# A change to a kernel

A Trainium2 kernel in raw Bass. Each change is traced through the code before it is run; then its result is given, and at the end why.

## The inputs

From the reference program:

~~~python
kernel_name = 'mk_gnn_resnorm_d2_gnn_r64_2502b6'
~~~

The reference program's inputs, by name, type and shape:

~~~text
x: float32 [100000, 64]
src: int32 [25000]
dst: int32 [25000]
edge_attr_32: float32 [25000, 32]
L1_gnn_W_m1: float32 [160, 80]
L1_gnn_b_m1: float32 [80]
L1_gnn_W_m2: float32 [80, 64]
L1_gnn_b_m2: float32 [64]
L1_gnn_W_c1: float32 [128, 96]
L1_gnn_b_c1: float32 [96]
L1_gnn_W_c2: float32 [96, 64]
L1_gnn_b_c2: float32 [64]
~~~

## The kernel

This version passes the check below. Parts that the changes do not touch are left out, as marked.

~~~python
from contextlib import ExitStack
import concourse.bass as bass
from concourse import mybir
from concourse.alu_op_type import AluOpType as ALU
F32 = mybir.dt.float32
F16 = mybir.dt.float16
BF16 = mybir.dt.bfloat16
I32 = mybir.dt.int32
ACT = mybir.ActivationFunctionType
AX = mybir.AxisListType
P = 128
N, D = 100000, 64
E, DE = 25000, 32
HM, HC = 80, 96
EPS = 1e-5
J = 16
NCH = P * J
CH = -(-N // NCH)
LASTP = (N - (CH - 1) * NCH) // J
TILES = 196
TPC = 4
ECH = TILES // TPC
EP = TILES * P
ROWS = TILES // 2
RE = 2 * P
OFF = 1 << 17
SEG = 8
# ... lines 28 to 33 stand in the diff
    def __init__(self, unroll, turn, slot):
        self.unroll, self.turn, self.slot = unroll, turn, slot
        self.n = turn * unroll + slot
    def back(self, k):
        turns, slot = divmod(self.slot - k, self.unroll)
        return Chunk(self.unroll, self.turn + turns, slot)
# ... lines 40 to 45 left out
    def real(self):
        return not isinstance(self.n, int) or 0 <= self.n < CH
    def after(self, k):
        return not isinstance(self.n, int) or self.n >= k
def run_chunks(eng, body, unroll, peel, skew, ahead=0):
    for n in range(peel):
        body(Chunk(unroll, n // unroll, n % unroll))
    last = (CH - 1 - ahead) // unroll
    with eng.Fori(peel // unroll, last) as turn:
        for slot in range(unroll):
            body(Chunk(unroll, turn, slot))
    for n in range(last * unroll, CH + skew):
        body(Chunk(unroll, n // unroll, n % unroll))
def build(nc, x, src, dst, edge_attr, w_m1, b_m1, w_m2, b_m2, w_c1, b_c1, w_c2, b_c2, out):
    with ExitStack() as ctx:
        def sb(name, shape, dt=F32):
            return ctx.enter_context(nc.sbuf_tensor(name, shape, dt))
        def sem(name):
            return ctx.enter_context(nc.semaphore(name))
        x1t = nc.dram_tensor("x1t", (N, D), F32).ap()
        dinv_t = nc.dram_tensor("dinv_t", (CH * NCH, 1), F32).ap()
# ... lines 67 to 72 left out
        x_all = sb("x_all", [P, ECH * 2 * EF])
        keys = x_all[:, 0:EP]
        d_all = sb("d_all", [P, ECH * 2 * TPC])
        x_in = sb("x_in", [P, 4, FREE])
        xT = sb("xT", [P, 2, FREE])
        cT = sb("cT", [P, 2 * FREE])
        zT = sb("zT", [P, 2, FREE])
        sq = sb("sq", [P, 2, FREE])
        outb = sb("outb", [P, 2, FREE])
        dinv = sb("dinv", [P, CH * J])
        eps_a = sb("eps_a", [P, CH * J])
        dsum = sb("dsum", [P, 3, J])
        dvar = sb("dvar", [P, 2 * J])
# ... lines 86 to 92 stand in the diff
        fsum = sb("fsum", [D, 2, EC])
        v_e = sb("v_e", [P, TPC, D])
        ag_e = sb("ag_e", [P, TPC, D])
        t_e = sb("t_e", [P, TPC, D])
        vc_e = sb("vc_e", [P, 2, TPC, D])
        sm = sb("sm", [P, 64])
        idx = sb("idx", [P, ECH, 16], I32)
        istage = sb("istage", [P, 5, 2, 2 * TPC], I32)
        same_prev = sb("same_prev", [P, TILES])
        same_next = sb("same_next", [P, TILES])
# ... lines 103 to 108 stand in the diff
        centre = sb("centre", [P, P])
        ident_b = sb("ident_b", [P, P], BF16)
        flip_b = sb("flip_b", [P, P], BF16)
        ones_b = sb("ones_b", [P, P], BF16)
        ones_f = sb("ones_f", [P, 1])
        iota_p = sb("iota_p", [P, P], F16)
# ... lines 115 to 124 left out
        rows = zT[:, :, :].rearrange("p a b -> p (a b)").rearrange("p (n e) -> p n e", e=RE)[0:ROWS]
        rwin = xT[0:ROWS, 0, 0:RE + 2].bitcast(I32)
        rsrc = xT[0:ROWS, 0, 260:260 + RE].bitcast(I32)
        rtmp = xT[0:ROWS, 0, 520:520 + RE].bitcast(I32)
        rsorted = xT[0:ROWS, 1, 0:RE].bitcast(I32)
        rtm2 = cT[0:ROWS, 0:RE].bitcast(I32)
        usum = sm[0:ROWS, 0:1]
# ... lines 132 to 138 stand in the diff
        dst_ef = cT[:, 456:456 + TILES]
        pos_f = cT[:, 656:656 + TILES]
        pos_i = cT[:, 1420:1420 + TILES].bitcast(I32)
        lower = sq[:, 0, 0:P]
        eq_t = sq[:, 0, P:2 * P]
        seg_n = sm[:, 8:8 + SEG + 1]
# ... lines 145 to 150 stand in the diff
        mask_m = halves(x_in[:, 3, :]) + halves(outb[:, 1, :])
        eattr = sq[:, 1, 0:2 * TPC * DE].rearrange("p (s t f) -> p s t f", s=2, t=TPC)
        eT = halves(xT[0:DE, 0, :])
        mT = halves(xT[0:D, 1, :])
        hT = cT[0:HM, EC:2 * EC]
        c2T = cT[0:HC + 1, 0:EC]
        comb_e = [zT[:, 0, s * EF:(s + 1) * EF].rearrange("p (t f) -> p t f", f=D) for s in range(2)]
        zc_e = [zT[:, 1, s * EF:(s + 1) * EF].rearrange("p (t f) -> p t f", f=D) for s in range(2)]
        sq_e = sq[:, 0, 0:EF].rearrange("p (t f) -> p t f", f=D)
        out_e = [outb[:, 0, s * EF:(s + 1) * EF] for s in range(2)]
        ps = ctx.enter_context(nc.psum_tensor("ps", [P, 8, 512], F32))
# ... lines 162 to 169 stand in the diff
        ps_u = ps[0:1, 7, 508:509]
        s_zeros = sem("s_zeros")
        s_guard = sem("s_guard")
        s_hfill = sem("s_hfill")
# ... lines 174 to 196 left out
        s_ri = sem("s_ri")
        s_iT = sem("s_iT")
        s_idx = sem("s_idx")
# ... lines 200 to 208 left out
        g_ia = sem("g_ia")
        g_x = [sem(f"g_x{i}") for i in range(2)]
        g_xk = [sem(f"g_xk{i}") for i in range(2)]
        g_ib = sem("g_ib")
        g_d = [sem(f"g_d{i}") for i in range(2)]
        g_dk = [sem(f"g_dk{i}") for i in range(2)]
# ... lines 215 to 217 left out
        d_sq1 = sem("d_sq1")
# ... lines 219 to 221 left out
        d_pow = sem("d_pow")
        d_x1 = sem("d_x1")
# ... lines 224 to 231 left out
        d_z = sem("d_z")
# ... lines 233 to 236 left out
        q_w = sem("q_w")
        q_wT = sem("q_wT")
        q_mask = sem("q_mask")
        q_f = sem("q_f")
        q_fT = sem("q_fT")
        q_v = sem("q_v")
        q_sq = sem("q_sq")
# ... lines 244 to 250 stand in the diff
        r_start = sem("r_start")
        r_is = sem("r_is")
        r_io = sem("r_io")
# ... lines 254 to 273 left out
        r_pow = sem("r_pow")
# ... lines 275 to 278 left out
        col3 = lambda a: a.rearrange("p (a b) -> p a b", b=D)
        wide = lambda a, n, f: a.unsqueeze(2).to_broadcast([a.shape[0], n, f])
# ... lines 281 to 284 left out
        def settled(eng):
            eng.sem_inc(s_settled, 1)
        @block.sync
        def _(sp):
# ... lines 289 to 322 left out
                sp.dma_start(dst_ap, src_ap).then_inc(s_weights, 16)
            def keep_x(c):
                sp.wait_ge(g_x[c.slot], 128 * (c.turn + 1))
# ... lines 326 to 336 stand in the diff
                    settled(sp)
                sp.dma_start(gx[:, c.slot, 0:EF], x_all[:, bass.ds(c.n * (2 * EF) + EF, EF)]
                             ).then_inc(q_ks[c.slot], 16)
            run_chunks(sp, keep_x, 2, 2, 0)
# ... lines 341 to 353 left out
        def _(act):
            def load(c):
                src_ap, parts = x_chunk(c.n, x)
                act.dma_start(x_in[0:parts, c.slot, :], src_ap).then_inc(d_x[c.slot], 16)
# ... lines 358 to 360 left out
            act.activation(zT[:, 1, 0:CH * J], zT[:, 0, 0:CH * J], ACT.Sqrt).then_inc(s_root, 1)
            act.wait_ge(s_dinv, 1)
            act.dma_start(dinv_t.rearrange("(c p j) a -> p c (j a)", p=P, j=J),
# ... lines 364 to 370 stand in the diff
                    dst_ap, parts = x_chunk(n.n, x1t)
                    act.dma_start(dst_ap, x_in[0:parts, n.slot, :]).then_inc(d_st1[n.slot], 16)
                if o.real():
                    act.wait_ge(d_out, o.n + 1)
                    dst_ap, parts = x_chunk(o.n, out)
                    act.dma_start(dst_ap, outb[0:parts, o.two, :]).then_inc(d_st[o.two], 16)
                if nxt.real() and nxt.after(4):
                    act.wait_ge(d_st1[nxt.slot], 16 * nxt.turn)
                    act.wait_ge(d_T, 2 * (nxt.n - 3))
                    load(nxt)
                if n.real():
# ... lines 382 to 385 left out
                    for i in range(2):
                        act.wait_ge(d_T, 2 * n.n + i + 1)
                        act.activation(xT[:, s, i * 512:(i + 1) * 512], ps_xT[:, i, :], ACT.Copy).then_inc(d_Ts, 1)
                if g.real():
# ... lines 390 to 392 left out
                    act.activation(sq[:, 1, :], ps_z[g.two], ACT.Square).then_inc(d_sq2, 1)
                for q in range(4):
# ... lines 395 to 401 left out
                    if q == 1 and c.real():
# ... lines 403 to 405 left out
                        act.activation(sq[:, 0, :], x_in[:, c.slot, :], ACT.Square).then_inc(d_sq1, 1)
                if n.real():
                    act.wait_ge(d_o, n.n + 1)
                    if n.after(2):
# ... lines 410 to 429 stand in the diff
                b, m, g, h = c.back(1), c.back(2), c.back(3), c.back(4)
                if c.real():
                    k = (CH - 1) - c.n
                    if c.after(2):
                        act.wait_ge(r_tm, c.n - 1)
                    act.activation(m_in[:, c.two, :, D:P],
                                   x_all[:, bass.ds(k * (2 * EF) + EF, EF)].rearrange("p (t f) -> p t f", f=D),
                                   ACT.Copy).then_inc(r_md, 1)
                if m.real():
# ... lines 439 to 441 left out
                    act.activation(hT, ps[0:HM, 3, :], ACT.Gelu, bias=bm1[:, 0:1]).then_inc(r_hg, 1)
# ... lines 443 to 475 left out
        def _(pe):
# ... lines 477 to 481 left out
            for a in range(2):
                for h in range(2):
                    mm = pe.transpose(ps_i[:, 4, a, h, :], rows[:, 6 + a, h * P:(h + 1) * P],
                                      ident[0:ROWS, 0:ROWS])
            mm.then_inc(s_iT, 1)
            def hist_tile(turn, slot, first, last):
                pe.wait_ge(s_onehot, 2 * (4 * turn + slot + 1))
                for b in range(2):
                    half = CH * J // 2
                    mm = pe.matmul(hist[:, b, :], ha[slot], hb[slot][:, b * half:(b + 1) * half],
                                   start=first, stop=last)
                mm.then_inc(s_hist, 1)
            for slot in range(4):
                hist_tile(0, slot, slot == 0, False)
# ... lines 496 to 504 stand in the diff
            mm.then_inc(s_iT, 1)
            pe.wait_ge(s_idx, 3)
            pe.matmul(ps_flip, flip[:, :], sq[:, 0, 0:TILES], start=True, stop=True).then_inc(s_iT, 1)
            with pe.Fori(EARLY, TILES // 4 - 1) as turn:
# ... lines 509 to 514 left out
            def dense(c):
                n, b = c.back(2), c.back(3)
                if n.real():
                    s = n.two
                    pe.wait_ge(d_x1, n.n + 1)
                    if n.after(1):
                        pe.wait_ge(d_og, n.n)
                    for i in range(2):
                        for k in range(4 * i, 4 * i + 4):
                            mm = pe.transpose(ps_xT[:, i, (k % 4) * P:(k % 4 + 1) * P],
# ... lines 525 to 534 left out
                    for q in range(4):
                        i, half = divmod(q, 2)
                        pe.wait_ge(d_cg, 4 * n.n + q + 1)
                        mm = pe.matmul(ps[half * D:(half + 1) * D, i, :], wc2[0:HC, :],
                                       cT[0:HC, half * FREE + i * 512:half * FREE + (i + 1) * 512],
                                       start=True, stop=True)
                    mm.then_inc(d_o, 1)
                if b.real():
# ... lines 543 to 546 left out
                    for k in range(J // 2):
                        mm = pe.matmul(ps_z[s][:, k * P:(k + 1) * P], zT[:, s, k * P:(k + 1) * P], centre[:, :],
                                       start=True, stop=True)
                    mm.then_inc(d_z, 1)
# ... lines 551 to 578 stand in the diff
                b, m, g = c.back(1), c.back(2), c.back(3)
                if m.real():
                    pe.wait_ge(r_xs, 3 * (m.n + 1))
# ... lines 582 to 585 left out
                    pe.matmul(ps[0:HM, 3, :], wme[:, :], eT[m.two], start=False, stop=True).then_inc(r_h, 1)
                if g.real():
# ... lines 588 to 590 left out
                    pe.matmul(ps[0:HC, 5, :], wc1[:, :], xin[g.slot], start=True, stop=True).then_inc(r_c, 1)
# ... lines 592 to 596 left out
                if b.real():
# ... lines 598 to 610 left out
                    for t in range(TPC):
                        u = TPC - 1 - t
                        mm = pe.matmul(ps[0:DE, 2, t * P:(t + 1) * P], eattr[:, b.two, u, :], flip[:, :],
                                       start=True, stop=True)
                    mm.then_inc(r_tm, 1)
                if g.real():
# ... lines 617 to 619 left out
                    for t in range(TPC):
                        pe.matmul(ps[:, 6 + g.two, t * D:(t + 1) * D], c2T[:, t * P:(t + 1) * P], wc2[:, :],
                                  start=True, stop=True)
                        mm = pe.matmul(ps[:, 6 + g.two, EF + t * D:EF + (t + 1) * D], xin[g.slot][D:P, t * P:(t + 1) * P],
                                       ident[D:P, D:P], start=True, stop=True)
                    mm.then_inc(r_o, 1)
            run_chunks(pe, messages, 4, 8, 3)
        @block.vector
        def _(dve):
            def then(ins, sem_, value):
                ins.then_inc(sem_, 1)
                dve.wait_ge(sem_, value)
            def newton(y, v, tmp, sem_, base):
                then(dve.scalar_tensor_tensor(tmp, y, -0.5, y, ALU.mult, ALU.mult), sem_, base + 1)
                then(dve.tensor_tensor(tmp, tmp, v, ALU.mult), sem_, base + 2)
                then(dve.scalar_tensor_tensor(y, tmp, 1.5, y, ALU.add, ALU.mult), sem_, base + 3)
            def rsqrt_step(k, y, v, tmp, sem_, base):
                if k > 1:
                    dve.wait_ge(sem_, base + k - 1)
                yi = y.bitcast(I32)
                if k == 1:
# ... lines 641 to 652 stand in the diff
            dve.memset(sort_i[0:1, 1:2], 2 * OFF).then_inc(s_guard, 1)
            dve.memset(sort_s, OFF).then_inc(s_guard, 1)
            dve.memset(rsrc, OFF).then_inc(s_hfill, 1)
            dve.memset(ones_b[:, :], 1.0).then_inc(s_ones, 1)
            dve.memset(ones_f[:, :], 1.0).then_inc(s_ones, 1)
            dve.memset(dvar[:, :], 1.0).then_inc(s_ones, 1)
# ... lines 659 to 662 left out
            dve.tensor_tensor(rows[:, 0, :], rwin[:, 1:RE + 1], rwin[:, 2:RE + 2], ALU.is_gt).then_inc(s_rank, 1)
            dve.wait_ge(s_rank, 1)
            dve.tensor_reduce(usum, rows[:, 0, :], AX.X, ALU.add).then_inc(s_ucount, 1)
            dve.wait_ge(s_hsrc, 32)
            dve.tensor_scalar(rtmp, rsrc, 4, P - 1, ALU.arith_shift_right, ALU.bitwise_and).then_inc(s_rank, 1)
            dve.tensor_scalar(rtm2, rsrc, J - 1, None, ALU.bitwise_and).then_inc(s_rank, 1)
# ... lines 669 to 716 left out
            here, prev, nxt = rwin[:, 1:RE + 1], rwin[:, 0:RE], rwin[:, 2:RE + 2]
            dve.tensor_copy(rows[:, 0, :], rsorted)
            dve.tensor_scalar(rows[:, 1, :], here, float(N - 1), None, ALU.min)
            then(dve.tensor_tensor(rows[:, 4, :], here, prev, ALU.is_equal), s_ri, 1)
            then(dve.tensor_tensor(rows[:, 5, :], here, nxt, ALU.is_equal), s_ri, 2)
            dve.scalar_tensor_tensor(rows[:, 2, :], rows[:, 5, :], float(OFF), here, ALU.mult, ALU.add
# ... lines 723 to 728 stand in the diff
            dve.tensor_copy(qh(sq[:, 0, 0:TILES]), by_tile(3)).then_inc(s_idx, 1)
            four = idx[:, :, :].rearrange("p (k2 x) (a i) -> p k2 x a i", x=1, i=TPC)
            for a in range(3):
                for h in range(2):
                    dve.tensor_copy(
                        four[:, :, 0, a, h::2],
# ... lines 735 to 741 stand in the diff
            with dve.Fori(EARLY, TILES // 4) as turn:
                for slot in range(4):
                    onehots(turn, slot, True)
            deg, root = zT[:, 0, 0:CH * J], zT[:, 1, 0:CH * J]
            dve.wait_ge(s_hist, TILES)
            dve.tensor_scalar(deg.rearrange("p (a b) -> p a b", a=2), hist, 1.0, None, ALU.add).then_inc(s_deg, 1)
# ... lines 748 to 757 left out
            dve.memset(cT[HC:HC + 1, 0:EC], 1.0).then_inc(s_biasrow, 1)
            dve.wait_ge(s_consts, 4)
            dve.tensor_tensor(centre[:, :], centre[:, :], ident[:, :], ALU.add).then_inc(s_centre, 1)
            def dense(c):
                a, b, g, h = c.back(1), c.back(3), c.back(4), c.back(5)
                chain = a.real() or h.real()
# ... lines 764 to 770 stand in the diff
                                             ALU.mult, ALU.add).then_inc(d_v1, 1)
                if h.real():
                    dve.wait_ge(d_s2, h.n + 1)
                    dve.tensor_scalar(dvar[:, J:2 * J], dsum[:, 2, :], 1.0 / D, EPS, ALU.mult, ALU.add
                                      ).then_inc(d_v2, 1)
                if c.real():
                    dve.wait_ge(d_x[c.slot], 16 * (c.turn + 1))
                    x3 = col3(x_in[:, c.slot, :])
                    dve.tensor_reduce(dsum[:, 0, :], x3, AX.X, ALU.add).then_inc(d_m, 1)
# ... lines 780 to 784 left out
                if c.real():
                    dve.wait_ge(d_m, 2 * c.n + 1)
                    dve.tensor_scalar(dsum[:, 0, :], dsum[:, 0, :], 1.0 / D, None, ALU.mult).then_inc(d_m, 1)
# ... lines 788 to 794 left out
                if c.real():
                    dve.wait_ge(d_m, 2 * (c.n + 1))
                    dve.tensor_tensor(x3, x3, wide(dsum[:, 0, :], J, D), ALU.subtract).then_inc(d_xc, 1)
                root_step(4)
                root_step(5)
# ... lines 800 to 815 stand in the diff
                    dve.tensor_tensor(col3(outb[:, s, :]), col3(ps_z[s]), wide(rstd[:, J:2 * J], J, D), ALU.mult
                                      ).then_inc(d_out, 1)
                if c.real():
                    dve.wait_ge(d_sq1, c.n + 1)
                    dve.tensor_reduce(dsum[:, 1, :], col3(sq[:, 0, :]), AX.X, ALU.add).then_inc(d_s1, 1)
            run_chunks(dve, dense, 4, 8, 5)
# ... lines 822 to 827 stand in the diff
                    ins = dve.tensor_scalar(mask_rhs[:, c.two, t, :], eye[:, :], same[:, bass.ds(k * TPC + u, 1)],
# ... lines 829 to 874 stand in the diff
                    if b.after(2):
                        dve.wait_ge(q_fT, b.n - 1)
                    if b.after(1):
                        dve.wait_ge(q_f, b.n)
                        carry = fsum[:, 1 - b.slot, EC - 1:EC]
                    else:
# ... lines 881 to 916 stand in the diff
                b, g, h, l = c.back(1), c.back(3), c.back(4), c.back(5)
                k = (CH - 1) - c.n
                rstd = erstd[:, l.two * TPC:(l.two + 1) * TPC]
                q = 4 * h.n
# ... lines 921 to 927 stand in the diff
                    dve.wait_ge(r_h, g.n + 1)
                    if g.after(1):
                        dve.wait_ge(r_box, g.n)
                        carry = xin[g.back(1).slot][0:D, EC - 1:EC]
                    else:
                        carry = 0.0
                    dve.tensor_tensor_scan(xin[g.slot][0:D, :], mask_m[g.slot][0:D, :], mT[g.two], carry,
                                           ALU.mult, ALU.add).then_inc(r_box, 1)
                if l.real():
                    dve.wait_ge(r_s, l.n + 1)
                    dve.tensor_scalar(evar, esum, 1.0 / D, EPS, ALU.mult, ALU.add).then_inc(r_var, 1)
                if h.real():
# ... lines 940 to 942 left out
                    dve.scalar_tensor_tensor(z, tile4(ps[:, 6 + h.two, EF:2 * EF]), 2.0, comb_e[h.two],
                                             ALU.mult, ALU.add).then_inc(r_z, 1)
# ... lines 945 to 963 left out
                if h.real():
                    dve.wait_ge(r_z, q + 3)
                    dve.tensor_tensor(z, z, wide(sm[:, 8:12], TPC, D), ALU.subtract).then_inc(r_z, 1)
                root_step(7)
                root_step(8)
                if b.real():
# ... lines 970 to 973 left out
                    if b.after(1):
                        dve.wait_ge(r_xd, b.n)
                        carry = xin[b.back(1).slot][D:P, EC - 1:EC]
                    else:
                        carry = 0.0
# ... lines 979 to 988 stand in the diff
                                      ).then_inc(r_out, 1)
                if h.real():
                    dve.wait_ge(r_sq, h.n + 1)
                    dve.tensor_reduce(esum, sq_e, AX.X, ALU.add).then_inc(r_s, 1)
            run_chunks(dve, messages, 4, 8, 5)
        @block.gpsimd
        def _(pool):
            pool.memset(ident[:, :], 1.0).then_inc(s_stage, 1)
# ... lines 997 to 1014 left out
            with pool.If(unsorted == 1):
# ... lines 1016 to 1025 left out
                with pool.Fori(0, TILES) as t:
                    pool.dma_start(sort_s, srcs[bass.ds(t * P, P), :]).then_inc(s_tile, 16)
                    pool.dma_start(sort_e, attrs[bass.ds(t * P, P), :]).then_inc(s_tile, 16)
                    pool.tensor_copy(sort_i[:, 0:1], pos_i[:, bass.ds(t, 1)]).then_inc(s_stage, 1)
                    pool.tensor_copy(sort_i[:, 1:2], dst_e[:, bass.ds(t, 1)]).then_inc(s_stage, 1)
                    pool.wait_ge(s_tile, 32 * (t + 1))
                    pool.wait_ge(s_stage, 3 + 2 * (t + 1))
                    at = bass.IndirectOffsetOnAxis(ap=sort_i[:, 0:1], axis=0)
                    settled(pool)
                    pool.indirect_dma_start(src_perm, at, sort_s, None).then_inc(s_perm, 16)
                    pool.indirect_dma_start(dst_perm, at, sort_i[:, 1:2], None).then_inc(s_perm, 16)
                    pool.indirect_dma_start(attr_perm, at, sort_e, None).then_inc(s_perm, 16)
                    pool.wait_ge(s_perm, 16 + 48 * (t + 1))
                pool.dma_start(srcs, src_perm).then_inc(s_back, 16)
                pool.dma_start(dsts[GUARD, :], dst_perm).then_inc(s_back, 16)
# ... lines 1041 to 1069 stand in the diff
            stage(2, zero, 2 * TPC, TPC, q_ic)
            run_chunks(pool, gather_x, 2, 2, 0, ahead=1)
            pool.wait_ge(s_dt, 16)
            run_chunks(pool, gather_d, 2, 2, 0, ahead=1)
            for i in range(4):
                pool.wait_ge(d_st1[i], 16 * ((CH - 1 - i) // 4 + 1))
            def scatter_x1(c):
                nxt, prev = c.back(-1), c.back(1)
                pool.wait_ge(q_ic, c.n + 1)
                pool.wait_ge(q_ks[c.slot], 16 * (c.turn + 1))
                settled(pool)
                for t in range(TPC):
                    if t == TPC - 1 and nxt.real():
                        if c.after(1):
                            pool.wait_ge(q_sc[prev.slot], 64 * (prev.turn + 1))
# ... lines 1085 to 1102 left out
            def messages(c):
                l = c.back(5)
                if c.real():
                    nxt, prev = c.back(-1), c.back(1)
# ... lines 1107 to 1118 left out
                if l.real():
                    nxt, prev = l.back(-1), l.back(1)
# ... lines 1121 to 1154 left out
~~~

## The check

Each version is built for the chip and then run in the instruction-level simulator with its race detector on. The run must end, and the outputs must be finite and agree with the reference within bounds. A version can fail by a data race, a semaphore race, a deadlock, NaN or inf, wrong values, a read of memory that it has not written, or a refusal by the build. The simulator fills memory that was never written with NaN and refuses most reads of bytes that still belong to an earlier tile.

## Change 1, to the kernel above

~~~diff
--- before.py
+++ after.py
@@ -28,6 +28,11 @@
 FREE = J * D
 EF = TPC * D
 EC = TPC * P
+RS = 9
+LOOK = 2
+KB = 112
+NB = CH * J // KB
+GD = 2 * TPC - LOOK
 EARLY = 3
 assert CH == ECH and LASTP * J == N - (CH - 1) * NCH
 class Chunk:
@@ -86,7 +91,7 @@
         drstd = sb("drstd", [P, 2, 2 * J])
         dnw = sb("dnw", [P, 2 * J])
         gx = sb("gx", [P, 2, 2 * EF])
-        gdv = sb("gdv", [P, 2, 2 * TPC])
+        gdv = sb("gdv", [P, 2, GD])
         w_x = sb("w_x", [P, 2, TPC, D])
         mask_rhs = sb("mask_rhs", [P, 2, TPC, P], BF16)
         mask = sb("mask", [P, EC])
@@ -103,6 +108,10 @@
         is_last = sb("is_last", [P, TILES])
         hp = sb("hp", [P, TILES])
         hcol = sb("hcol", [P, TILES])
+        lp = sb("lp", [P, TILES])
+        lcol = sb("lcol", [P, TILES])
+        iota_cf = sb("iota_cf", [P, CH * J], F16)
+        elast = sb("elast", [P, 2, TPC])
         flag = sb("flag", [1, 1], I32)
         ident = sb("ident", [P, P])
         flip = sb("flip", [P, P])
@@ -132,7 +141,7 @@
         hist_b = outb[:, :, :].rearrange("p a b -> p (a b)").bitcast(BF16)
         hb = [hist_b[:, i * CH * J:(i + 1) * CH * J] for i in range(4)]
         ha = [hist_b[:, 4 * CH * J + i * P:4 * CH * J + (i + 1) * P] for i in range(4)]
-        iota_c = cT[:, 1024:1024 + CH * J // 2].bitcast(F16)
+        iota_c = iota_cf[:, :]
         zeros = mask[0:EP - E, 0:DE]
         seg_out = outb[:, :, :].rearrange("p a b -> p (a b)").bitcast(BF16)[:, 0:EP // SEG]
         dst_e = cT[:, 256:256 + TILES].bitcast(I32)
@@ -145,6 +154,11 @@
         sort_i = sm[:, 32:34].bitcast(I32)
         sort_s = sm[:, 34:35].bitcast(I32)
         sort_e = sq[:, 1, 0:DE]
+        parts = xT[0:KB, :, :].rearrange("p a b -> p (a b)").bitcast(BF16)[:, 0:3 * NB * P].rearrange("p (a b) -> p a b", a=3)
+        l_hot = sq[:, :, :].rearrange("p a b -> p (a b)").bitcast(BF16)[:, 0:2 * LOOK * CH * J
+                                                                          ].rearrange("p (s i b) -> p s i b", s=2, i=LOOK)
+        l_hT = cT[0:KB, :].bitcast(BF16)[:, 0:LOOK * NB * P].rearrange("p (i b) -> p i b", i=LOOK)
+        l_sel = xT[:, 1, 512:512 + LOOK * P].rearrange("p (i b) -> p i b", i=LOOK)
         m_in = x_in[:, 0, :].rearrange("p (s t f) -> p s t f", s=2, t=TPC)
         halves = lambda a: [a[:, i * EC:(i + 1) * EC] for i in range(2)]
         xin = halves(x_in[:, 1, :]) + halves(x_in[:, 2, :])
@@ -162,8 +176,10 @@
         ps_xT = ps[:, 0:2, :]
         ps_z = [ps[:, 4 + 2 * s:6 + 2 * s, :].rearrange("p a b -> p (a b)") for s in range(2)]
         ps_w = [ps[0:D, s, :] for s in range(2)]
-        ps_mask = [ps[0:D, 2 + s, :] for s in range(2)]
-        ps_ag = [ps[:, 4 + s, 0:EF] for s in range(2)]
+        ps_mask = ps[0:D, 2, :]
+        ps_ag = [ps[:, 3, s * EF:(s + 1) * EF] for s in range(2)]
+        ps_hT = [ps[0:KB, 4 + i, :].bitcast(BF16)[:, 0:NB * P] for i in range(LOOK)]
+        ps_look = [ps[:, 6 + s, 0:LOOK * P] for s in range(2)]
         hist = ps[:, 0:2, 0:CH * J // 2]
         ps_i = ps[:, 2:7, 0:4 * ROWS].rearrange("p a (n h q) -> p a n h q", n=2, h=2)
         ps_flip = ps[:, 7, 0:TILES]
@@ -244,7 +260,15 @@
         q_s = sem("q_s")
         q_var = sem("q_var")
         q_pow = sem("q_pow")
+        q_last = sem("q_last")
         q_xd = sem("q_xd")
+        q_dT = sem("q_dT")
+        q_part = sem("q_part")
+        q_hot = sem("q_hot")
+        q_hT = sem("q_hT")
+        q_hTs = sem("q_hTs")
+        q_look = sem("q_look")
+        q_sel = sem("q_sel")
         q_ks = [sem(f"q_ks{i}") for i in range(2)]
         q_ic = sem("q_ic")
         q_sc = [sem(f"q_sc{i}") for i in range(2)]
@@ -326,11 +350,11 @@
                 settled(sp)
                 sp.dma_start(x_all[:, bass.ds(c.n * (2 * EF), 2 * EF)], gx[:, c.slot, :]).then_inc(g_xk[c.slot], 16)
             def keep_d(c):
-                sp.wait_ge(g_d[c.slot], 128 * (c.turn + 1))
+                sp.wait_ge(g_d[c.slot], 16 * GD * (c.turn + 1))
                 settled(sp)
-                sp.dma_start(d_all[:, bass.ds(c.n * (2 * TPC), 2 * TPC)], gdv[:, c.slot, :]).then_inc(g_dk[c.slot], 16)
+                sp.dma_start(d_all[:, bass.ds(c.n * (2 * TPC) + LOOK, GD)], gdv[:, c.slot, :]).then_inc(g_dk[c.slot], 16)
             def scatter_source(c):
-                sp.wait_ge(q_xd, 2 * (c.n + 1))
+                sp.wait_ge(q_xd, c.n + 1)
                 settled(sp)
                 if c.after(2):
                     sp.wait_ge(q_sc[c.slot], 64 * c.turn)
@@ -364,7 +388,7 @@
                           dinv[:, :].rearrange("p (c j) -> p c j", j=J)).then_inc(s_dt, 16)
             act.wait_ge(s_weights, 16 * 14)
             def dense(c):
-                n, g, o = c.back(2), c.back(4), c.back(6)
+                a, n, g, o = c.back(1), c.back(2), c.back(4), c.back(6)
                 nxt = c.back(-1)
                 if n.real():
                     act.wait_ge(d_x1, n.n + 1)
@@ -410,20 +434,53 @@
                         act.wait_ge(d_z, n.n - 1)
                     act.activation(zT[:, n.two, :], ps_xT.rearrange("p a b -> p (a b)"), ACT.Gelu,
                                    bias=bc2[:, 0:1]).then_inc(d_og, 1)
+                if a.real():
+                    act.wait_ge(d_pow, RS * (a.n + 1))
+                    for j in range(J):
+                        xa = x_in[:, a.slot, j * D:(j + 1) * D]
+                        ins = act.activation(xa, xa, ACT.Copy, scale=drstd[:, a.two, j:j + 1])
+                    ins.then_inc(d_x1, 1)
             run_chunks(act, dense, 4, 8, 6, ahead=1)
             def sums_pass(c):
-                g = c.back(2)
+                b, h = c.back(1), c.back(4)
+                g = c.back(3)
+                if b.real():
+                    act.wait_ge(q_wT, b.n + 1)
+                    if b.after(1):
+                        act.wait_ge(q_f, b.n)
+                    act.activation(mask[0:D, :], ps_mask, ACT.Copy).then_inc(q_mask, 1)
                 if c.real():
-                    act.wait_ge(q_wT, c.n + 1)
-                    if c.after(1):
-                        act.wait_ge(q_f, c.n)
-                    act.activation(mask[0:D, :], ps_mask[c.slot], ACT.Copy).then_inc(q_mask, 1)
+                    act.wait_ge(g_xk[c.slot], 16 * (c.turn + 1))
+                    act.wait_ge(g_dk[c.slot], 16 * (c.turn + 1))
+                    if c.after(2):
+                        act.wait_ge(q_wT, c.n - 1)
+                    for t in range(TPC):
+                        ins = act.activation(w_x[:, c.slot, t, :], x_all[:, bass.ds(c.n * (2 * EF) + t * D, D)], ACT.Copy,
+                                             scale=d_all[:, bass.ds(c.n * (2 * TPC) + TPC + t, 1)])
+                    ins.then_inc(q_w, 1)
+                    for t in range(TPC):
+                        ins = act.activation(mask_rhs[:, c.slot, t, :], ident_b[:, :], ACT.Copy,
+                                             scale=same_prev[:, bass.ds(c.n * TPC + t, 1)])
+                    ins.then_inc(q_w, 1)
+                if b.real():
+                    act.wait_ge(q_hT, b.n + 1)
+                    if b.after(1):
+                        act.wait_ge(q_look, b.n)
+                    for i in range(LOOK):
+                        ins = act.activation(l_hT[:, i, :], ps_hT[i], ACT.Copy)
+                    ins.then_inc(q_hTs, 1)
                 if g.real():
                     act.wait_ge(q_v, 7 * (g.n + 1))
                     if g.after(1):
                         act.wait_ge(q_s, g.n)
                     act.activation(t_e[:, :, :], vc_e[:, g.slot, :, :], ACT.Square).then_inc(q_sq, 1)
-            run_chunks(act, sums_pass, 2, 4, 2)
+                if h.real():
+                    act.wait_ge(q_last, h.n + 1)
+                    for t in range(TPC):
+                        ins = act.activation(x_all[:, bass.ds(h.n * (2 * EF) + EF + t * D, D)], vc_e[:, h.slot, t, :],
+                                             ACT.Copy, scale=elast[:, h.slot, t:t + 1])
+                    ins.then_inc(q_xd, 1)
+            run_chunks(act, sums_pass, 2, 4, 4)
             act.sem_inc(r_start, 1)
             act.wait_ge(r_start, 4)
             def messages(c):
@@ -496,9 +553,9 @@
             with pe.Fori(1, EARLY) as turn:
                 for slot in range(4):
                     hist_tile(turn, slot, False, False)
-            pe.wait_ge(s_ri, 4)
+            pe.wait_ge(s_ri, 10)
             pe.wait_ge(s_idx, 2)
-            for a in range(6):
+            for a in range(8):
                 for h in range(2):
                     mm = pe.transpose(ps_i[:, a // 2, a % 2, h, :], rows[:, a, h * P:(h + 1) * P],
                                       ident[0:ROWS, 0:ROWS])
@@ -551,28 +608,53 @@
             run_chunks(pe, dense, 4, 8, 3)
             pe.wait_ge(d_og, CH)
             pe.wait_ge(d_out, CH)
+            for k in range(NB):
+                mm = pe.transpose(ps[0:KB, k // 4, (k % 4) * P:(k % 4 + 1) * P], dinv[:, k * KB:(k + 1) * KB], ident[:, :])
+            mm.then_inc(q_dT, 1)
+            pe.wait_ge(q_part, 5)
             def sums_pass(c):
-                b = c.back(1)
-                if c.real():
-                    pe.wait_ge(q_w, 2 * (c.n + 1))
-                    if c.after(2):
-                        pe.wait_ge(q_f, c.n - 1)
+                b, m = c.back(1), c.back(2)
+                if m.real():
+                    pe.wait_ge(q_f, m.n + 1)
+                    if m.after(2):
+                        pe.wait_ge(q_v, 7 * (m.n - 1))
                     settled(pe)
                     for t in range(TPC):
-                        pe.transpose(ps_w[c.slot][:, t * P:(t + 1) * P], w_x[:, c.slot, t, :], ident[:, :])
-                    pe.matmul(ps_mask[c.slot], ones_b[:, 0:D],
-                              mask_rhs[:, c.slot, :, :].rearrange("p t e -> p (t e)"),
-                              start=True, stop=True).then_inc(q_wT, 1)
+                        mm = pe.transpose(ps_ag[m.slot][:, t * D:(t + 1) * D], fsum[:, m.slot, t * P:(t + 1) * P],
+                                          ident[0:D, 0:D])
+                    mm.then_inc(q_fT, 1)
+                    pe.wait_ge(q_hTs, m.n + 1)
+                    if m.after(2):
+                        pe.wait_ge(q_sel, 3 * (m.n - 1))
+                    for i in range(LOOK):
+                        for k in range(NB):
+                            for part in range(3):
+                                mm = pe.matmul(ps_look[m.slot][:, i * P:(i + 1) * P], l_hT[:, i, k * P:(k + 1) * P],
+                                               parts[:, part, k * P:(k + 1) * P],
+                                               start=k == 0 and part == 0, stop=k == NB - 1 and part == 2)
+                    mm.then_inc(q_look, 1)
                 if b.real():
-                    pe.wait_ge(q_f, b.n + 1)
+                    pe.wait_ge(q_w, 2 * (b.n + 1))
                     if b.after(2):
-                        pe.wait_ge(q_v, 7 * (b.n - 1))
+                        pe.wait_ge(q_f, b.n - 1)
+                    if b.after(1):
+                        pe.wait_ge(q_mask, b.n)
                     settled(pe)
                     for t in range(TPC):
-                        mm = pe.transpose(ps_ag[b.slot][:, t * D:(t + 1) * D], fsum[:, b.slot, t * P:(t + 1) * P],
-                                          ident[0:D, 0:D])
-                    mm.then_inc(q_fT, 1)
-            run_chunks(pe, sums_pass, 2, 4, 1)
+                        pe.transpose(ps_w[b.slot][:, t * P:(t + 1) * P], w_x[:, b.slot, t, :], ident[:, :])
+                    pe.matmul(ps_mask, ones_b[:, 0:D],
+                              mask_rhs[:, b.slot, :, :].rearrange("p t e -> p (t e)"),
+                              start=True, stop=True).then_inc(q_wT, 1)
+                    pe.wait_ge(q_hot, b.n + 1)
+                    if b.after(1):
+                        pe.wait_ge(q_hTs, b.n)
+                    settled(pe)
+                    for i in range(LOOK):
+                        for k in range(NB):
+                            mm = pe.transpose(ps_hT[i][:, k * P:(k + 1) * P], l_hot[:, b.slot, i, k * KB:(k + 1) * KB],
+                                              ident_b[:, :])
+                    mm.then_inc(q_hT, 1)
+            run_chunks(pe, sums_pass, 2, 4, 2)
             pe.sem_inc(r_start, 1)
             pe.wait_ge(r_start, 4)
             def messages(c):
@@ -641,12 +723,18 @@
                     ins = dve.tensor_scalar(yi, v.bitcast(I32), 1, None, ALU.arith_shift_right)
                 elif k == 2:
                     ins = dve.tensor_scalar(yi, yi, -1.0, float(0x5F3759DF), ALU.mult, ALU.add)
-                elif k % 3 == 0:
-                    ins = dve.scalar_tensor_tensor(tmp, y, -0.5, y, ALU.mult, ALU.mult)
-                elif k % 3 == 1:
+                elif k == 3:
+                    ins = dve.tensor_tensor(tmp, y, y, ALU.mult)
+                elif k == 5:
+                    ins = dve.scalar_tensor_tensor(tmp, tmp, -10.0 / 3.0, tmp, ALU.add, ALU.mult)
+                elif k == 6:
+                    ins = dve.scalar_tensor_tensor(y, tmp, 5.0, y, ALU.add, ALU.mult)
+                elif k == 7:
+                    ins = dve.scalar_tensor_tensor(tmp, y, -0.5 * 0.375 ** 3, y, ALU.mult, ALU.mult)
+                elif k == 9:
+                    ins = dve.scalar_tensor_tensor(y, tmp, 1.5 * 0.375, y, ALU.add, ALU.mult)
+                else:
                     ins = dve.tensor_tensor(tmp, tmp, v, ALU.mult)
-                else:
-                    ins = dve.scalar_tensor_tensor(y, tmp, 1.5, y, ALU.add, ALU.mult)
                 ins.then_inc(sem_, 1)
             dve.memset(mask[:, :], 0.0).then_inc(s_zeros, 1)
             dve.memset(sort_i[0:1, 0:1], -1).then_inc(s_guard, 1)
@@ -723,6 +811,12 @@
                                      ).then_inc(s_ri, 1)
             dve.scalar_tensor_tensor(rows[:, 3, :], rows[:, 4, :], float(OFF), here, ALU.mult, ALU.add
                                      ).then_inc(s_ri, 1)
+            then(dve.tensor_scalar(rtmp, here, float(N - 1), None, ALU.min), s_ri, 5)
+            dve.tensor_scalar(rtm2, rtmp, J - 1, None, ALU.bitwise_and).then_inc(s_ri, 1)
+            then(dve.tensor_scalar(rsrc, rtmp, 11, 4, ALU.arith_shift_right, ALU.logical_shift_left), s_ri, 7)
+            dve.tensor_tensor(rows[:, 7, :], rsrc, rtm2, ALU.add).then_inc(s_ri, 1)
+            then(dve.tensor_scalar(rtmp, rtmp, 4, P - 1, ALU.arith_shift_right, ALU.bitwise_and), s_ri, 9)
+            dve.tensor_copy(rows[:, 6, :], rtmp).then_inc(s_ri, 1)
             dve.wait_ge(s_iT, 3)
             by_tile = lambda a: ps_i[:, a // 2, a % 2, :, :]
             qh = lambda a: a.rearrange("p (q h) -> p h q", h=2)
@@ -735,7 +829,9 @@
                         ps_i[:, a // 2, a % 2, h, :].rearrange("p (k i) -> p k i", i=2)).then_inc(s_idx, 1)
             dve.tensor_copy(qh(same_prev[:, :]), by_tile(4)).then_inc(s_idx, 1)
             dve.tensor_copy(qh(same_next[:, :]), by_tile(5)).then_inc(s_idx, 1)
-            dve.wait_ge(s_idx, 11)
+            dve.tensor_copy(qh(lp[:, :]), by_tile(6)).then_inc(s_idx, 1)
+            dve.tensor_copy(qh(lcol[:, :]), by_tile(7)).then_inc(s_idx, 1)
+            dve.wait_ge(s_idx, 13)
             dve.tensor_scalar(is_last[:, :], same_next[:, :], -1.0, 1.0, ALU.mult, ALU.add).then_inc(s_idx, 1)
             dve.wait_ge(s_iT, 4)
             dve.tensor_copy(four[:, :, 0, 3, :], ps_flip.rearrange("p (k i) -> p k i", i=TPC)).then_inc(s_idx, 1)
@@ -764,7 +860,9 @@
                 rstd = drstd[:, a.two, :]
                 def root_step(k):
                     if chain:
-                        rsqrt_step(k, rstd, dvar[:, :], dnw[:, :], d_pow, 11 * a.n)
+                        rsqrt_step(k, rstd, dvar[:, :], dnw[:, :], d_pow, RS * a.n)
+                if a.back(2).real():
+                    dve.wait_ge(d_x1, a.n - 1)
                 if a.real():
                     dve.wait_ge(d_s1, a.n + 1)
                     dve.scalar_tensor_tensor(dvar[:, 0:J], dsum[:, 1, :], 1.0 / D, eps_a[:, bass.ds(a.n * J, J)],
@@ -800,16 +898,11 @@
                 if g.real():
                     dve.wait_ge(d_sq2, g.n + 1)
                     dve.tensor_reduce(dsum[:, 2, :], col3(sq[:, 1, :]), AX.X, ALU.add).then_inc(d_s2, 1)
-                for k in range(6, 12):
+                for k in range(6, RS + 1):
                     root_step(k)
-                if a.real():
-                    dve.wait_ge(d_pow, 11 * (a.n + 1))
-                    dve.wait_ge(d_sq1, a.n + 1)
-                    xa = col3(x_in[:, a.slot, :])
-                    dve.tensor_tensor(xa, xa, wide(rstd[:, 0:J], J, D), ALU.mult).then_inc(d_x1, 1)
                 if h.real():
                     s = h.two
-                    dve.wait_ge(d_pow, 11 * (a.n + 1))
+                    dve.wait_ge(d_pow, RS * (a.n + 1))
                     dve.wait_ge(d_sq2, h.n + 1)
                     if h.after(2):
                         dve.wait_ge(d_st[s], 16 * h.uses)
@@ -822,6 +915,15 @@
             tile4 = lambda a: a.rearrange("p (t f) -> p t f", t=TPC)
             evar, erstd, enw = sm[:, 16:16 + TPC], sm[:, 20:28], sm[:, 28:28 + TPC]
             esum = sm[:, 12:12 + TPC]
+            dT = ps[0:KB, 0:2, :].rearrange("p a b -> p (a b)")[:, 0:NB * P]
+            rest = zT[0:KB, 0, 0:NB * P]
+            dve.wait_ge(q_dT, 1)
+            dve.wait_ge(d_z, CH)
+            then(dve.tensor_copy(parts[:, 0, :], dT), q_part, 1)
+            then(dve.tensor_tensor(rest, dT, parts[:, 0, :], ALU.subtract), q_part, 2)
+            then(dve.tensor_copy(parts[:, 1, :], rest), q_part, 3)
+            then(dve.tensor_tensor(rest, rest, parts[:, 1, :], ALU.subtract), q_part, 4)
+            dve.tensor_copy(parts[:, 2, :], rest).then_inc(q_part, 1)
             def spread_factors(c, k, eye, same, reverse):
                 for t in range(TPC):
                     u = TPC - 1 - t if reverse else t
@@ -829,46 +931,47 @@
                                             None, ALU.mult)
                 return ins
             def sums_pass(c):
-                b, g, h = c.back(1), c.back(2), c.back(3)
+                b, m, g, h = c.back(1), c.back(2), c.back(3), c.back(4)
                 s = h.slot
                 rstd = erstd[:, s * TPC:(s + 1) * TPC]
                 if g.real():
-                    dcol = d_all[:, bass.ds(g.n * (2 * TPC) + TPC, TPC)]
+                    dcol = d_all[:, bass.ds(g.n * (2 * TPC), TPC)]
                     xd = tile4(x_all[:, bass.ds(g.n * (2 * EF) + EF, EF)])
+                q = 7 * g.n
                 def root_step(k):
                     if h.real():
-                        rsqrt_step(k, rstd, evar, enw, q_pow, 11 * h.n)
+                        rsqrt_step(k, rstd, evar, enw, q_pow, RS * h.n)
                 if h.real():
                     dve.wait_ge(q_s, h.n + 1)
                     dve.tensor_scalar(evar, esum, 1.0 / D, EPS, ALU.mult, ALU.add).then_inc(q_var, 1)
-                if c.real():
-                    dve.wait_ge(g_xk[c.slot], 16 * (c.turn + 1))
-                    dve.wait_ge(g_dk[c.slot], 16 * (c.turn + 1))
-                    if c.after(2):
-                        dve.wait_ge(q_wT, c.n - 1)
-                    dve.tensor_tensor(w_x[:, c.slot, :, :], tile4(x_all[:, bass.ds(c.n * (2 * EF), EF)]),
-                                      wide(d_all[:, bass.ds(c.n * (2 * TPC), TPC)], TPC, D), ALU.mult).then_inc(q_w, 1)
+                if g.real():
+                    dve.wait_ge(q_sel, 3 * (g.n + 1))
+                    dve.wait_ge(g_dk[g.slot], 16 * (g.turn + 1))
+                    dve.tensor_tensor(sm[:, 4:8], dcol, dcol, ALU.mult).then_inc(q_v, 1)
                 if h.real():
                     dve.wait_ge(q_var, h.n + 1)
                 root_step(1)
                 if c.real():
-                    spread_factors(c, c.n, ident_b, same_prev, False).then_inc(q_w, 1)
+                    if c.after(2):
+                        dve.wait_ge(q_hT, c.n - 1)
+                    settled(dve)
+                    for i in range(LOOK):
+                        ins = dve.tensor_scalar(l_hot[:, c.slot, i, :], iota_c, lcol[:, bass.ds(c.n * TPC + i, 1)],
+                                                None, ALU.is_equal)
+                    ins.then_inc(q_hot, 1)
                 root_step(2)
-                q = 7 * g.n
-                if g.real():
-                    dve.tensor_tensor(sm[:, 4:8], dcol, dcol, ALU.mult).then_inc(q_v, 1)
-                root_step(3)
-                if g.real():
-                    dve.wait_ge(q_fT, g.n + 1)
+                if g.real():
+                    dve.wait_ge(g_xk[g.slot], 16 * (g.turn + 1))
                     dve.wait_ge(q_v, q + 1)
                     dve.scalar_tensor_tensor(v_e[:, :, :], wide(sm[:, 4:8], TPC, D), 1.0, xd, ALU.add, ALU.mult
                                              ).then_inc(q_v, 1)
-                root_step(4)
-                if g.real():
+                root_step(3)
+                if g.real():
+                    dve.wait_ge(q_fT, g.n + 1)
                     dve.wait_ge(q_v, q + 2)
                     dve.tensor_tensor(ag_e[:, :, :], tile4(ps_ag[g.slot]), wide(dcol, TPC, D), ALU.mult
                                       ).then_inc(q_v, 1)
-                root_step(5)
+                root_step(4)
                 if b.real():
                     dve.wait_ge(q_wT, b.n + 1)
                     dve.wait_ge(q_mask, b.n + 1)
@@ -881,36 +984,45 @@
                         carry = 0.0
                     dve.tensor_tensor_scan(fsum[:, b.slot, :], mask[0:D, :], ps_w[b.slot], carry, ALU.mult, ALU.add
                                            ).then_inc(q_f, 1)
-                root_step(6)
+                root_step(5)
                 if g.real():
                     dve.wait_ge(q_v, q + 3)
                     dve.tensor_tensor(v_e[:, :, :], v_e[:, :, :], ag_e[:, :, :], ALU.add).then_inc(q_v, 1)
-                root_step(7)
+                root_step(6)
                 if g.real():
                     dve.wait_ge(q_v, q + 4)
                     dve.tensor_reduce(sm[:, 8:12], v_e[:, :, :], AX.X, ALU.add).then_inc(q_v, 1)
-                root_step(8)
+                root_step(7)
+                if m.real():
+                    dve.wait_ge(q_look, m.n + 1)
+                    settled(dve)
+                    for i in range(LOOK):
+                        dve.scalar_tensor_tensor(l_sel[:, i, :], iota_p[:, :], lp[:, bass.ds(m.n * TPC + i, 1)],
+                                                 ps_look[m.slot][:, i * P:(i + 1) * P], ALU.is_equal, ALU.mult
+                                                 ).then_inc(q_sel, 1)
                 if g.real():
                     dve.wait_ge(q_v, q + 5)
                     dve.tensor_scalar(sm[:, 8:12], sm[:, 8:12], 1.0 / D, None, ALU.mult).then_inc(q_v, 1)
-                root_step(9)
+                root_step(8)
+                if m.real():
+                    dve.wait_ge(q_sel, 3 * m.n + 2)
+                    dve.tensor_reduce(d_all[:, bass.ds(m.n * (2 * TPC), LOOK)], l_sel[:, :, :], AX.X, ALU.add
+                                      ).then_inc(q_sel, 1)
                 if g.real():
                     dve.wait_ge(q_v, q + 6)
+                    if g.after(2):
+                        dve.wait_ge(q_xd, g.n - 1)
                     dve.tensor_tensor(vc_e[:, g.slot, :, :], v_e[:, :, :], wide(sm[:, 8:12], TPC, D), ALU.subtract
                                       ).then_inc(q_v, 1)
-                root_step(10)
-                root_step(11)
+                root_step(9)
                 if h.real():
-                    dve.wait_ge(q_pow, 11 * (h.n + 1))
-                    then(dve.tensor_tensor(sm[:, 0:TPC], rstd, is_last[:, bass.ds(h.n * TPC, TPC)], ALU.mult),
-                         q_xd, 2 * h.n + 1)
-                    dve.wait_ge(q_v, 7 * (h.n + 1))
-                    dve.tensor_tensor(tile4(x_all[:, bass.ds(h.n * (2 * EF) + EF, EF)]), vc_e[:, s, :, :],
-                                      wide(sm[:, 0:TPC], TPC, D), ALU.mult).then_inc(q_xd, 1)
+                    dve.wait_ge(q_pow, RS * (h.n + 1))
+                    dve.tensor_tensor(elast[:, s, :], rstd, is_last[:, bass.ds(h.n * TPC, TPC)], ALU.mult
+                                      ).then_inc(q_last, 1)
                 if g.real():
                     dve.wait_ge(q_sq, g.n + 1)
                     dve.tensor_reduce(esum, t_e[:, :, :], AX.X, ALU.add).then_inc(q_s, 1)
-            run_chunks(dve, sums_pass, 2, 4, 3)
+            run_chunks(dve, sums_pass, 2, 4, 4)
             dve.sem_inc(r_start, 1)
             dve.wait_ge(r_start, 4)
             def messages(c):
@@ -921,7 +1033,7 @@
                 z = zc_e[h.two]
                 def root_step(i):
                     if l.real():
-                        rsqrt_step(i, rstd, evar, enw, r_pow, 11 * l.n)
+                        rsqrt_step(i, rstd, evar, enw, r_pow, RS * l.n)
                 if g.real():
                     dve.wait_ge(r_mg, g.n + 1)
                     dve.wait_ge(r_xs, 3 * (g.n + 1))
@@ -979,10 +1091,8 @@
                     dve.tensor_tensor_scan(xin[b.slot][D:P, :], mask_m[b.slot][D:P, :], ps[D:P, 0, :], carry,
                                            ALU.mult, ALU.add).then_inc(r_xd, 1)
                 root_step(9)
-                root_step(10)
-                root_step(11)
                 if l.real():
-                    dve.wait_ge(r_pow, 11 * (l.n + 1))
+                    dve.wait_ge(r_pow, RS * (l.n + 1))
                     if l.after(2):
                         dve.wait_ge(r_sc[l.two], 64 * l.uses)
                     dve.tensor_tensor(tile4(out_e[l.two]), zc_e[l.two], wide(rstd, TPC, D), ALU.mult
@@ -1041,29 +1151,30 @@
                 pool.dma_start(attrs, attr_perm).then_inc(s_back, 16)
                 pool.wait_ge(s_back, 48)
             pool.sem_inc(s_sorted, 1)
-            pool.wait_ge(s_idx, 13)
+            pool.wait_ge(s_idx, 15)
             def stage(use, c, first, width, staged):
                 settled(pool)
                 pool.tensor_copy(istage[:, use, c.slot, 0:width],
                                  idx[:, bass.ds(c.n, 1), first:first + width].rearrange("p a b -> p (a b)")
                                  ).then_inc(staged, 1)
-            def gather_both(use, c, staged, landed, kept, source, place):
+            def gather_both(use, c, staged, landed, kept, source, columns, place):
                 nxt, prev = c.back(-1), c.back(1)
                 pool.wait_ge(staged, c.n + 1)
                 if c.after(2):
                     pool.wait_ge(kept[c.slot], 16 * c.turn)
                 settled(pool)
-                for i in range(2 * TPC):
+                for i, column in enumerate(columns):
                     if i == TPC and nxt.real():
                         if c.after(1):
-                            pool.wait_ge(landed[prev.slot], 128 * (prev.turn + 1))
+                            pool.wait_ge(landed[prev.slot], 16 * len(columns) * (prev.turn + 1))
                         stage(use, nxt, 0, 2 * TPC, staged)
-                    at = bass.IndirectOffsetOnAxis(ap=istage[:, use, c.slot, i:i + 1], axis=0)
+                    at = bass.IndirectOffsetOnAxis(ap=istage[:, use, c.slot, column:column + 1], axis=0)
                     pool.indirect_dma_start(place(i), None, source, at).then_inc(landed[c.slot], 16)
+            D_COLUMNS = list(range(TPC + LOOK, 2 * TPC)) + list(range(TPC))
             def gather_x(c):
-                gather_both(0, c, g_ia, g_x, g_xk, x, lambda i: gx[:, c.slot, i * D:(i + 1) * D])
+                gather_both(0, c, g_ia, g_x, g_xk, x, list(range(2 * TPC)), lambda i: gx[:, c.slot, i * D:(i + 1) * D])
             def gather_d(c):
-                gather_both(1, c, g_ib, g_d, g_dk, dinv_t, lambda i: gdv[:, c.slot, i:i + 1])
+                gather_both(1, c, g_ib, g_d, g_dk, dinv_t, D_COLUMNS, lambda i: gdv[:, c.slot, i:i + 1])
             zero = Chunk(2, 0, 0)
             stage(0, zero, 0, 2 * TPC, g_ia)
             stage(1, zero, 0, 2 * TPC, g_ib)
~~~

### Trace

1. The hunks, in order.
- Constants: RS=9, LOOK=2, KB=112, NB=784/112=7, GD=6.
- SBUF: gdv shrinks to 6 columns; lp, lcol, iota_cf and elast are new; iota_c leaves cT.
- Aliases: parts (xT, 112 partitions), l_hot (sq), l_hT (cT, 112 partitions), l_sel (xT).
- PSUM: ps_mask becomes bank 2 only, both ps_ag halves go into bank 3, ps_hT takes banks 4-5, ps_look banks 6-7.
- Semaphores q_last, q_dT, q_part, q_hot, q_hT, q_hTs, q_look, q_sel are new; q_xd now counts 1 per chunk.
- sync: keep_d moves 6 columns. scalar: dense x1 scaling; sums_pass gains w_x, mask_rhs, l_hT copies and the final scaling.
- tensor: eight row transposes, dinv transposes, lookup matmuls.
- vector: new rsqrt steps, lookup indices in rows 6 and 7, splitting, one-hots, selection.
- gpsimd: D_COLUMNS; s_idx 13 becomes 15.

2. Sizes. The new buffers add 784·2 + 1568 + 32 − 16 = 3152 bytes per partition. The printed buffers, from x_all at 100352 down to iota_p, sum to about 199 KB, with only small weights unseen. The usable size is about 208 KiB (212992 bytes), so space closes.

3. Index arithmetic. Node n sits at dinv partition (n>>4)&127, column (n>>11)·16+(n&15). Row 7 is `rtmp, 11, 4` shifted plus `rtm2`; row 6 is the partition. For n=99999: 48·16+15=783 and partition 105, in range. s_ri runs 4, 5, 6, 7, 8, 9, 10, and the in-place rtmp step follows the wait for 7, so the shift and the mask have read it. Tensor waits for 10. Transposes a=6,7 use ps_i index 3, which is bank 5, inside banks 2-6. The s_idx increments rise by two and the printed waits go 11→13 and 13→15.

4. Column order. D_COLUMNS=[6,7,0,1,2,3] lands at d_all offsets 2..7: dst tiles 2,3, then src 0..3. The lookup fills offsets 0,1 with dst tiles 0,1. `dcol` reads 0..3 and w_x reads offset TPC+t, so both match. Six gathers of 16 give 96, which is 16·GD in keep_d and `16 * len(columns)` in the restaging. The restaging at i==4 still occurs.

5. rsqrt. With h=v·y², steps 3-6 give y(h²−10h/3+5), which is 8/3 of the third-order update; steps 7-9 fold 0.375 back in through 0.375³ and 1.5·0.375. An initial error near 3% falls to about 1e-4 and then about 1e-8. Nine increments match RS.

6. Dense x1 on scalar. Does drstd[a.two] get overwritten too early? Vector waits `d_x1, a.n - 1`, so chunk a−2 is done. Does it deadlock? Scalar trip c waits for d_pow of a=c−1, whose chain needs s1(c−1) and s2(c−5) from vector trip c−1; the sq2 wait in vector trip c is met earlier in scalar trip c. It closes.

7. Split of dinv. Banks 0-1 receive 4+3 transposes after `d_og, CH` and `d_out, CH`. `rest` overwrites zT only after `d_z, CH`. parts covers flat float columns 0..1343 of xT and l_sel 1536..1791, which are disjoint. Three bf16 parts recover float32. `q_part, 5` precedes new tensor writes to banks 0-1.

8. sums_pass handshakes, middle trip. l_hot(c) waits for hT(c−2); ps_hT(b) waits for q_hTs of b−1; l_hT(b) waits for look(b−1); ps_look(m) waits for sel(m−2); vc_e(g) waits for xd(g−2). elast[0](48) at c=52: at c=51 vector waited q_xd≥47, so xd(46) is done. Cycle check: scalar trip c needs look(c−2), which needs hTs(c−2) from scalar trip c−1, scan(c−2) from vector trip c−1 and vc_e(c−4) from the same vector trip. All lie earlier, so there is no cycle.

9. Bank 3. Tensor writes ps_ag(m) after `q_f, m.n + 1` and `q_v, 7 * (m.n - 1)`. Both are met in vector trip m+1. Vector reads ps_ag(m−1), the other half of the bank, in trip m+2, waiting for q_fT≥m. With m=10, fT(10) is released in trip 11 and ps_ag(9) is read in trip 12 with nothing ordering the two. The Trainium skill's PSUM page says two engines on one bank and quadrant collide even at disjoint columns. In likely time the transposes run soon after release while vector first does a reduction, two 784-wide compares and more, so actual overlap is unlikely. This is possible trouble, if the detector judges order by bank.

10. cT aliasing. l_hT is `cT[0:KB, :].bitcast(BF16)[:, 0:LOOK*NB*P]`: partitions 0..111, 1792 bf16, float columns 0..895. Which earlier contents must survive? `dve.memset(cT[HC:HC+1, 0:EC], 1.0)` puts ones in partition 96, columns 0..511, before the dense pass. Dense reads `cT[0:HC, ...]`, so row 96 is not needed there. In messages, `c2T = cT[0:HC + 1, 0:EC]` multiplies `wc2[:, :]`, and row 96 is what brings in the last row of wc2, the output bias.

11. Does the row survive? Scalar now executes `act.activation(l_hT[:, i, :], ps_hT[i], ACT.Copy)` for all 49 chunks over 112 partitions. For i=0 this is float columns 0..447 and for i=1 448..895, so all of row 96, columns 0..511, is overwritten. The contents become one-hot bits for block column 96: mostly zero, with an occasional bf16 1.0 in either half of a word. They are finite. The diff adds no new memset, and the printed messages code has none; only a left-out line could restore it.

12. Effect. From the first message chunk, the 97-row matmul adds about 0·bias where 1·bias is due, for nearly every edge. The row is initialised and r_start orders the phases, so no fault of reading or ordering arises here. A per-feature bias missing before the layer norm changes out, unless b_c2 is drawn as zero, which the inputs shown do not tell.

13. Weighing. The overwritten ones row is certain on every schedule; the bank 3 sharing is possible and depends on how the detector treats disjoint columns of a bank. Both runs would reach the end without a hang. The forecast is finite but wrong edge-node outputs from the lost bias, with a bank conflict as the main alternative.

Verdict before the run: it gives wrong values (chance of passing: 13 in 100).

### Result

The version failed with a data race.

~~~text
PsumBankConflict: PSUM bank conflict (core 0): DVE READ(ps) and the earlier PE WRITE(ps) both use PSUM bank 3, partitions 0-31, and nothing orders them: the earlier instruction is PE instruction #1685 and engine DVE is only synchronized with PE instructions through #1681.
Prior Instruction I-2937 :  PE Matmult out=[dt.float32@ps_set+1984:[[4096, 128], [1, 64]]] in=[dt.float32@ident_set:[[128, 64], [1, 64]], dt.float32@fsum_set+896:[[1024, 64], [1, 128]]] start_tensor_calc=True stop_tensor_calc=True is_transpose=True tile_size=(64, 128) tile_position=(0, 0)  update:S[q_fT]++1
Current Instruction I-5063 : DVE TensorTensor wait:S[q_v]>=2 out=[dt.float32@ag_e_set:[[256, 128], [1, 256]]] in=[dt.float32@ps_set+1536:[[4096, 128], [1, 256]], dt.float32@d_all_set:[[392, 128], [1, 4], [0, 64]]] op=AluOpType.mult  update:S[q_v]++1
~~~

## Trying a fix

Step 9 found this: PE #1685 ends the slot-1 transposes (ps+1984) while DVE, at `q_v>=2`, reads slot 0 (ps+1536), both in bank 3. PE must wait for the previous chunk's third `q_v` count. Steps 10-11's lost ones row needs restoring; ACT's final `x_all` write needs its completion wait.

~~~diff
--- before.py
+++ after.py
@@ -482,4 +482,5 @@
                     ins.then_inc(q_xd, 1)
             run_chunks(act, sums_pass, 2, 4, 4)
+            act.wait_ge(q_xd, CH)
             act.sem_inc(r_start, 1)
             act.wait_ge(r_start, 4)
@@ -617,6 +618,6 @@
                 if m.real():
                     pe.wait_ge(q_f, m.n + 1)
-                    if m.after(2):
-                        pe.wait_ge(q_v, 7 * (m.n - 1))
+                    if m.after(1):
+                        pe.wait_ge(q_v, 7 * (m.n - 1) + 3)
                     settled(pe)
                     for t in range(TPC):
@@ -1024,4 +1025,5 @@
                     dve.tensor_reduce(esum, t_e[:, :, :], AX.X, ALU.add).then_inc(q_s, 1)
             run_chunks(dve, sums_pass, 2, 4, 4)
+            then(dve.memset(cT[HC:HC + 1, 0:EC], 1.0), q_part, 6)
             dve.sem_inc(r_start, 1)
             dve.wait_ge(r_start, 4)
~~~

Tensor trip c now waits for `ag_e` of chunk c-3 in vector trip c, which needs only tensor trip c-1, so no cycle appears. The memset follows the last `q_look` and precedes `r_start`; `q_part` reaches 6 after its waiter passed 5. Waiting for `q_xd` 49 cannot stall. No space is added. The remaining risk is a left-out early write into the reused `sq`, `xT` or `zT`, or another same-engine read. Chance of passing: 73 in 100.

The patched version passed the check.

The pass confirms that the `+ 3` wait cures the bank 3 conflict, giving up the overlap of one chunk's transposes with the previous read; nothing ran on a chip. The memset and `q_xd` wait were not tested alone, so both "needs" are unproven: they guess at left-out lines on the row and `r_start`. "needs only tensor trip c-1" is false: vector also waits for `g_xk` and `g_dk`, without a cycle.

## Why change 1 failed

The deciding rule is in the Trainium skill's PSUM page: two engines in one bank and quadrant collide even at disjoint columns. Before the change `ps_ag` was `ps[:, 4 + s, 0:EF]`, one bank per slot, so a wait guarding reuse of the same slot was enough. For a TensorE write and a VectorE read, the reader can get wrong data on a chip when the accesses overlap; no run on a chip is shown.

The trace in hindsight. Step 9 found this pair of accesses, with the two slots the other way round in its example, then marked it down: "actual overlap is unlikely", "if the detector judges order by bank". Likely timing orders nothing. The check runs with a race detector and fails a version by a data race, and the page that step 9 cites counts disjoint columns as a collision. The waits that step 9 names on the two engines already leave the pair unordered.

Step 13 went wrong by ranking the lost ones row of steps 10 to 12 first. That the printed copies overwrite the row does hold, but wrong values do not follow from it with certainty: those steps themselves allowed a zero `b_c2` and conceded that a line not printed could restore the row. The patched version writes the row again, so its pass does not show whether the loss would have changed the outputs.

Even had the values been wrong, the conflict comes in `sums_pass`, before `messages` writes any output from that row. The growth of 3152 bytes in step 2 holds.

To carry over. When double-buffered PSUM slots are packed into one bank on the same 32-partition quadrant, check that the write of one slot is ordered against the other engine's read of the other slot; a wait that only protects reuse of the same slot is no longer enough.
